# A change to a kernel

A Trainium2 kernel in raw Bass for eight cores. Each change is traced through the code before it is run; then its result is given, and at the end why.

## The kernel

This version passes the check below. Parts that the changes do not touch are left out, as marked.

~~~python
from contextlib import ExitStack
import numpy as np
import concourse.bass as bass
from concourse import mybir
F32 = mybir.dt.float32
F16 = mybir.dt.float16
BF16 = mybir.dt.bfloat16
U32 = mybir.dt.uint32
U16 = mybir.dt.uint16
ALU = mybir.AluOpType
ACT = mybir.ActivationFunctionType
AX_X = mybir.AxisListType.X
P = 128
D = 256
DH = D // P
LN_EPS = 1e-5
def wait_count(eng, sem, count):
    if count > 0:
        eng.wait_ge(sem, count)
# ... lines 20 to 34 left out
    def sb(self, name, shape, dt=F32):
        return self.stack.enter_context(self.nc.sbuf_tensor(f"{self.name}_{name}", shape, dt))
# ... lines 37 to 41 left out
def make_identities(nc, *idents):
    with Chip(nc, "ident") as c:
        zeroed = c.sem("zeroed")
        with nc.Block() as block:
            @block.gpsimd
            def _(pool):
# ... lines 48 to 50 left out
                for m in idents:
                    pool.affine_select(out=m[:], in_=m[:], compare_op=ALU.not_equal, fill=1.0,
                                       base=0, pattern=[[-1, P]], channel_multiplier=1)
def row_statistics(c, st, NT, mean, rstd, var_eps=None, x=None, x_in=None):
# ... lines 55 to 61 left out
    def statistics(dve):
# ... lines 63 to 68 left out
        dve.tensor_tensor(w[0][:], m0, m1, ALU.add)
        dve.tensor_tensor(w[1][:], m0, m1, ALU.subtract)
        dve.tensor_tensor(w[2][:], v0, v1, ALU.add)
# ... lines 72 to 74 left out
        dve.tensor_scalar(w[2][:], w[2][:], 1.0 / D, LN_EPS, ALU.mult, ALU.add)
        dve.drain()
        dve.scalar_tensor_tensor(out=w[1][:], in0=w[3][:], scalar=0.25, in1=w[2][:],
                                 op0=ALU.mult, op1=ALU.add).then_inc(var_ready, 1)
# ... lines 79 to 88 left out
def newton(dve, r, v, tmp):
# ... lines 90 to 93 left out
    dve.tensor_scalar(tmp, tmp, -0.5, 1.5, ALU.mult, ALU.add)
# ... lines 95 to 97 left out
def peer_ffn(nc, name, x, st, ident, ident16, NALL, NT, w, yT_dram, keys_dram, x_in=None):
    gamma, beta, w_q, keysT, key_inT, key_out = w
    H, K, NK, KD = 8, 8, 64, 128
    NE = NK * NK
    NJ = NE // P
    JG = 4
    NG = NJ // JG
    HK = H * K
    S = 2 * H * NK
    HM = P // 4
    MQ = P // 2 // NG
    WS = 4096.0
    KS = 64.0
# ... lines 111 to 114 left out
    with Chip(nc, name) as c:
        SPLIT_KEYS = x_in is not None
        keyin = c.sb("keyin", [P, 2, DH * NE], F16)
        keyout = c.sb("keyout", [P, 2, NJ * D], F16)
        wcp = c.sb("wcp", [P, 2, DH, S], F16)
        shift = c.sb("shift", [P, S], F16)
        shift_rows = c.sb("shift_rows", [P, P], F16)
        RT = LEAD + 1
        yTp = c.sb("yTp", [P, RT, 2, DH, P], F16)
# ... lines 124 to 128 left out
        PIECE = NJ * D // PIECES
        assert DH * NE == NJ * D
        def piece_of(buf, part, i):
            return buf[:, part, i * PIECE:(i + 1) * PIECE]
        KEYS = tuple((buf, which, part) for which, buf in enumerate((keyin, keyout)) for part in range(2))
        with Chip(nc, name + "a") as a:
            mean, rstd = a.sb("mean", [P, NALL]), a.sb("rstd", [P, NALL])
            wq = a.sb("wq", [P, 2 * H, D])
            kT = a.sb("kT", [P, 2 * H, NK])
            gb = a.sb("gb", [P, 2, DH])
            RY = 4
            y = a.sb("y", [P, RY, 2, D])
            yT = a.sb("yT", [P, RY, DH, 2, P])
            yTh = a.sb("yTh", [P, RY, 2, DH, 2, P], F16)
            wc = a.sb("wc", [P, DH, S])
            shift_wide, shift_high = a.sb("shift_wide", [P, S]), a.sb("shift_high", [P, S], F16)
# ... lines 145 to 184 left out
            with nc.Block() as block:
                @block.sync
                def _(sp):
# ... lines 188 to 201 left out
                    for buf, which, part in () if SPLIT_KEYS else KEYS:
                        sp.dma_start(buf[:, part, :], keys_dram[which, part]).then_inc(keys_there, 16)
                    for k in range(RY):
                        sp.wait_ge(stored[k], 16 * len(range(k, KEPT, RY)))
                def key_rest(dve, i):
                    dve.wait_ge(key_high, i + 1)
                    dve.scalar_tensor_tensor(out=piece_of(keyin, 1, i), in0=raw[:, i % RAW, :], scalar=KS,
                                             in1=piece_of(keyin, 0, i), op0=ALU.mult, op1=ALU.subtract
                                             ).then_inc(keys_low, 1)
                @block.gpsimd
                def _(pool):
# ... lines 213 to 215 left out
                    for i in range(PAIRS):
                        if i < KEPT:
                            pool.wait_ge(yT_ready, i + 1)
                            pool.tensor_tensor(yTh[:, i % RY, 1], yT[:, i % RY], yTh[:, i % RY, 0], ALU.subtract
                                               ).then_inc(y_low, 1)
                @block.vector
                def _(dve):
                    statistics(dve)
                    def y_pair(i, k):
                        wait_count(dve, transposed, i - RY + 1)
                        for a in range(2):
                            t = 2 * i + a
                            ins = dve.tensor_scalar(y[:, i % RY, a, :], tile_of(x, t), mean[:, one(t)], rstd[:, one(t)],
                                                    ALU.subtract, ALU.mult)
                        ins.then_inc(y_ready, 1)
                    def stats_pair(i, k):
                        dve.wait_ge(yT_ready, i + 1)
                        for h in range(DH):
                            st = bst[:, h, i, :]
                            ins = dve.bn_stats(st, yT[:, i % RY, h, :, :].rearrange("p a n -> p (a n)"))
                        ins.then_inc(stats_done, 1)
# ... lines 237 to 249 left out
                    dve.tensor_scalar(rv[:], mv[:, :, 1], 1e-5, None, ALU.add).then_inc(var_ready, 1)
# ... lines 251 to 259 left out
                    dve.tensor_tensor(xbias[:], gb[:, 1, :], rt[:], ALU.subtract)
                    dve.tensor_scalar(xscale[:], xscale[:], KS, None, ALU.mult)
                    dve.drain()
                    dve.tensor_copy(xbias_wide[:], xbias[:].unsqueeze(2).broadcast_to([P, DH, P])).then_inc(affine_ready, 1)
                    dve.wait_ge(fold_copied, 2 * DH)
                    for h in range(DH):
                        dve.wait_ge(scaled_high, h + 1)
                        dve.scalar_tensor_tensor(out=wcp[:, 1, h, :], in0=wc[:, h, :], scalar=xscale[:, h:h + 1],
                                                 in1=wcp[:, 0, h, :], op0=ALU.mult, op1=ALU.subtract)
                    dve.wait_ge(shift_copied, 2)
                    dve.tensor_tensor(shift[:], shift_wide[:], shift_high[:], ALU.subtract)
# ... lines 271 to 273 left out
                def _(pe):
# ... lines 275 to 282 left out
                    def fold(n):
# ... lines 284 to 288 left out
                        for r in range(H):
                            mm = pe.matmul(psW[:, n % 2, r * NK:(r + 1) * NK], wq[:, half * H + r, hd * P:(hd + 1) * P],
                                           kT[:, half * H + r, :], start=True, stop=True)
# ... lines 292 to 306 left out
                def _(act):
                    root(act)
                    def yT_pair(i, k):
# ... lines 310 to 313 left out
                        if i < KEPT:
                            act.activation(yTh[:, i % RY, 0].rearrange("p h a n -> p (h a n)"), psT[:, i % RY, :], ACT.Copy)
                        act.activation(yT[:, i % RY].rearrange("p h a n -> p (h a n)"), psT[:, i % RY, :], ACT.Copy
                                       ).then_inc(yT_ready, 1)
                        if SPLIT_KEYS:
                            act.wait_ge(keys_in[i % RAW], 16 * (i // RAW + 1))
                            act.activation(piece_of(keyin, 0, i), raw[:, i % RAW, :], ACT.Copy, scale=KS
# ... lines 321 to 323 left out
                    for n, pairs in enumerate(FOLDS):
                        pairs_of(act, FOLDS[n - 1] if n else 2, pairs, yT_pair)
                        act.wait_ge(folded, n + 1)
                        act.activation(wc[:, n // 2, (n % 2) * 512:(n % 2 + 1) * 512], psW[:, n % 2, :],
                                       ACT.Copy).then_inc(fold_copied, 1)
# ... lines 329 to 335 left out
                    for n in range(2):
                        act.wait_ge(shift_done, n + 1)
                        act.activation(shift_high[:, n * 512:(n + 1) * 512], psW[:, n, :], ACT.Copy, scale=KS)
                        act.activation(shift_wide[:, n * 512:(n + 1) * 512], psW[:, n, :], ACT.Copy, scale=KS
                                       ).then_inc(shift_copied, 1)
        with Chip(nc, name + "b") as b:
            sim = b.sb("sim", [P, S])
            top = b.sb("top", [P, 2 * H, K])
            topi = b.sb("topi", [P, 2 * H, K], U32)
            topf = b.sb("topf", [P, K, 2 * H], F16)
            pairs = b.sb("pairs", [P, H * K * K])
            pair = pairs[:].rearrange("p (h a b) -> p h a b", h=H, a=K)
            hot = pairs[:].bitcast(F16).rearrange("p (k n) -> p k n", k=K)
            best = b.sb("best", [P, K, H])
            pick = b.sb("pick", [P, K, H], U16)
            rank = b.sb("rank", [P, 2, HK], U16)
            ixy = b.sb("ixy", [P, 2, HK], F16)
            upper = b.sb("upper", [P, 2, HK], F16)
            expo = b.sb("expo", [P, K, H])
            ex = b.sb("ex", [P, K, H])
# ... lines 356 to 370 stand in the diff
            psO = b.ps("psO", [P, 2, 512])
            psA = b.ps("psA", [P, 2, 512])
            psS = b.ps("psS", [P, 512])
            psX = b.ps("psX", [P, 2, 512])
            psI = b.ps("psI", [P, 1024], F16)
            sims_done, sim_copied, sim_used = (
                b.sem(n) for n in ("sims_done", "sim_copied", "sim_used"))
            expo_ready, ex_ready, cat_ready, cat_turned, catT_ready = (
                b.sem(n) for n in ("expo_ready", "ex_ready", "cat_ready", "cat_turned", "catT_ready"))
            factors_ready, built, A_ready = b.sem("factors_ready"), b.sem("built"), b.sem("A_ready")
# ... lines 381 to 390 left out
                first = sum(n for at, n in SPLITS.items() if at < (t, g))
                return range(first, first + SPLITS.get((t, g), 0) if SPLIT_KEYS else first)
            def run(eng, step):
                for t in range(-LEAD, NT):
                    step(t, t // 2)
            def has(t):
                return 0 <= t < NT
            with nc.Block() as block:
# ... lines 399 to 405 stand in the diff
                            for i in splits(t, g):
                                pool.wait_ge(out_high, i + 1)
                                pool.tensor_tensor(piece_of(keyout, 1, i), G[:, i % RING, :], piece_of(keyout, 0, i),
                                                   ALU.subtract).then_inc(out_low, 1)
                    run(pool, step)
                @block.sync
                def _(sp):
                    def load_out_keys(i):
                        wait_count(sp, out_low, i - RING + 1)
                        src = key_out.rearrange("(c j) d -> c (j d)", j=NJ)
                        sp.dma_start(G[:, i % RING, :], src[:, i * PIECE:(i + 1) * PIECE]).then_inc(out_in[i % RING], 16)
                    def step(t, i, k=None):
# ... lines 418 to 425 left out
                        if SPLIT_KEYS and 0 <= t < len(KEYS):
                            buf, which, part = KEYS[t]
                            if buf is keyout:
                                sp.wait_ge(out_low, PIECES)
                            sp.dma_start(keys_dram[which, part], buf[:, part, :]).then_inc(keys_kept, 16)
# ... lines 431 to 434 left out
                def _(pe):
# ... lines 436 to 450 left out
                    def combine(t, g, k):
# ... lines 452 to 456 left out
                        for j in range(JG):
                            jj = g * JG + j
                            for n, (gp, kp) in enumerate(PASSES):
                                mm = pe.matmul(psX[:, k, 0:D], GP[:, g % RING, gp, j * P:(j + 1) * P],
                                               keyout[:, kp, jj * D:(jj + 1) * D],
                                               start=(jj == 0 and n == 0), stop=(jj == NJ - 1 and n == 2))
                        mm.then_inc(prod_used, 1)
                    def build(u, q):
                        h = q // (NG // 2)
# ... lines 466 to 475 stand in the diff
                        wait_count(pe, sim_copied, 2 * u + s)
                        cols = slice(s * 512, (s + 1) * 512)
                        for h in range(DH):
                            for n, (wp, yp) in enumerate(PASSES):
                                pe.matmul(psS[:], yTp[:, u % RT, yp, h, :], wcp[:, wp, h, cols],
                                          start=(h == 0 and n == 0), stop=False)
                        pe.matmul(psS[:], shift_rows[:], shift[:, cols], start=False, stop=True).then_inc(sims_done, 1)
                    def turn(u):
                        pe.wait_ge(cat_ready, u + 1)
                        wait_count(pe, catT_ready, u)
                        for n in range(NC):
                            mm = pe.transpose(psI[:, n * P:(n + 1) * P], cat[:, n, :, :].rearrange("p s n -> p (s n)"),
# ... lines 488 to 508 left out
                def _(act):
                    def split_high(t, g):
                        for i in splits(t, g):
                            act.wait_ge(out_in[i % RING], 16 * (i // RING + 1))
                            act.activation(piece_of(keyout, 0, i), G[:, i % RING, :], ACT.Copy, scale=KS)
                            act.activation(G[:, i % RING, :], G[:, i % RING, :], ACT.Copy, scale=KS).then_inc(out_high, 1)
                    def high(t, g):
                        act.wait_ge(prod_ready, NG * t + g + 1)
                        wait_count(act, prod_used, NG * t + g - RING + 1)
                        act.activation(GP[:, g % RING, 0, :], G[:, g % RING, :], ACT.Copy).then_inc(high_ready, 1)
                    def step(t, i, k=None):
                        k = t % 2 if k is None else k
                        u = t + LEAD
                        for g in range(NG):
# ... lines 523 to 529 left out
                                               ).then_inc(gelu_done, 1)
                            if g > 0 and has(t):
                                high(t, g - 1)
                            if g == 0 and has(t - 1):
                                high(t - 1, NG - 1)
                            if g == 2 and has(t + 2):
                                v = t + 2
                                act.wait_ge(cat_turned, v + 1)
# ... lines 538 to 544 stand in the diff
                                wait_count(act, prod_ready, NG * t)
                                dst = A[:, 1 - k, :, :].rearrange("p j (s m) -> p j s m", s=2)[:, :, :, g * MQ:(g + 1) * MQ]
                                src = psA[:, g % 2, :].rearrange("p (m s j) -> p j s m", s=2, j=NJ)
                                act.activation(dst, src, ACT.Copy, scale=PS / WS).then_inc(A_ready, 1)
                            if g == 6 and has(t + 3):
                                act.wait_ge(expo_ready, t + 4)
                                act.activation(ex[:], expo[:], ACT.Exp, scale=1 / KS).then_inc(ex_ready, 1)
                            if g in (4, 6) and has(u):
# ... lines 553 to 555 left out
                                act.activation(sim[:, half * 512:(half + 1) * 512], psS[:], ACT.Copy).then_inc(sim_copied, 1)
# ... lines 557 to 559 left out
                def _(dve):
# ... lines 561 to 563 left out
                        if g == 0:
                            dve.wait_ge(A_ready, NG * t + NG)
                        dve.tensor_tensor(G[:, g % RING, :], G[:, g % RING, :],
                                          A[:, k, g * JG:(g + 1) * JG, :].rearrange("p j n -> p (j n)"),
                                          ALU.mult).then_inc(prod_ready, 1)
                    def low(t, g):
                        dve.wait_ge(high_ready, NG * t + g + 1)
                        dve.tensor_tensor(GP[:, g % RING, 1, :], G[:, g % RING, :], GP[:, g % RING, 0, :], ALU.subtract
# ... lines 572 to 593 stand in the diff
                                if r % H == 0:
                                    dve.wait_ge(sim_copied, 2 * u + r // H + 1)
                                dve.max(top[:, r, :], sim[:, r * NK:(r + 1) * NK])
                        elif g == 1:
                            dve.drain()
                            for r in range(2 * H):
                                ins = dve.max_index(topi[:, r, :], top[:, r, :], sim[:, r * NK:(r + 1) * NK])
                            ins.then_inc(sim_used, 1)
                            dve.tensor_tensor(pair, top[:, 0:H, :].unsqueeze(3).broadcast_to([P, H, K, K]),
                                              top[:, H:2 * H, :].unsqueeze(2).broadcast_to([P, H, K, K]), ALU.add)
                        elif g == 2:
                            dve.drain()
                            dve.tensor_copy(topf[:].rearrange("p k r -> p r k"), topi[:])
                            for r in range(H):
                                dve.max(best[:, :, r], pair[:, r, :, :].rearrange("p a b -> p (a b)"))
                        elif g == 3:
                            dve.drain()
                            dve.tensor_tensor(expo[:], best[:], best[:, 0:1, :].broadcast_to([P, K, H]),
                                              ALU.subtract).then_inc(expo_ready, 1)
                            for r in range(H):
                                dve.max_index(pick[:, :, r], best[:, :, r], pair[:, r, :, :].rearrange("p a b -> p (a b)"))
                        elif g == 4:
# ... lines 616 to 619 left out
                            dve.tensor_tensor(hot, rank[:].rearrange("p a n -> p (a n)").unsqueeze(1).broadcast_to([P, K, 2 * HK]),
                                              iota8[:], ALU.is_equal)
                        elif g == 5:
                            hv = hot.rearrange("p k (a r h) -> p (k a) r h", a=2, h=H)
                            of = topf[:].rearrange("p k (a h) -> p (k a) h", a=2).unsqueeze(2).broadcast_to([P, 2 * K, K, H])
                            dve.tensor_tensor(hv, hv, of, ALU.mult)
                        elif g == 6:
                            for width in (K // 2, K // 4):
                                dve.drain()
                                dve.tensor_tensor(hot[:, 0:width], hot[:, 0:width], hot[:, width:2 * width], ALU.add)
                            dve.drain()
                            dve.tensor_tensor(ixy[:].rearrange("p a n -> p (a n)"), hot[:, 0], hot[:, 1], ALU.add)
                            dve.drain()
                            dve.tensor_scalar(upper[:, 0, :], ixy[:, 1, :], float(NJ), None, ALU.is_ge)
                            dve.tensor_scalar(upper[:, 1, :], ixy[:, 1, :], float(NJ), 1.0, ALU.is_ge, ALU.subtract)
                        else:
                            twice = lambda ap: ap.unsqueeze(1).broadcast_to([P, 2, HK])
                            dve.wait_ge(ex_ready, u + 1)
                            dve.tensor_reduce(total[:], ex[:].rearrange("p k h -> p h k"), AX_X, ALU.add)
                            dve.drain()
                            wait_count(dve, cat_turned, u)
# ... lines 641 to 647 stand in the diff
                                out=out, in0=ex[:], scalar=WS, in1=inv[:].unsqueeze(1).broadcast_to([P, K, H]),
# ... lines 649 to 658 stand in the diff
                        xt = tile_of(x, t)
                        dve.scalar_tensor_tensor(out=xt, in0=psX[:, k, 0:D], scalar=0.5 / (PS * KS), in1=xt,
                                                 op0=ALU.mult, op1=ALU.add).then_inc(x_added, 1)
                    def row_stats(t):
                        dve.bn_stats(st[:, t, :], x[:, t, :])
                    def step(t, i, k=None):
                        k = t % 2 if k is None else k
                        for g in range(NG):
# ... lines 667 to 694 left out
def moe_ffn(nc, name, x, st, ident, NT, w, tokens=None, x_stored=None):
    gate_w, gate_b, expert_w, expert_b = w
    E, KTOP = 8, 2
    SCORE_EPS, W_MIN = 1e-4, 0.1
    KS = 512.0
# ... lines 700 to 703 left out
    with Chip(nc, name) as c:
        mean, rstd = c.sb("mean", [P, NT]), c.sb("rstd", [P, NT])
        ew = c.sb("ew", [P, DH, E * D])
        ewp = c.sb("ewp", [P, 2, DH, E * D], F16)
# ... lines 708 to 711 left out
        iota = c.sb("iota", [P, E], U32)
        y = c.sb("y", [P, GT, D])
        yT = c.sb("yT", [P, 2, GT, DH, P])
        yTp = c.sb("yTp", [P, 2, 2, GT, DH, P], F16)
# ... lines 716 to 761 left out
        with nc.Block() as block:
            @block.gpsimd
            def _(pool):
                pool.iota(iota[:], [[1, E]], base=0, channel_multiplier=0).then_inc(consts, 1)
                def step(n, k):
                    for half in range(2 if has(n + 1) else 0):
                        pool.wait_ge(turn_copied, turns_before(n + 1) + half + 1)
                        tiles = slice(2 * half, 2 * half + 2)
                        pool.tensor_tensor(yTp[:, 1 - k, 1, tiles, :, :], yT[:, 1 - k, tiles, :, :],
                                           yTp[:, 1 - k, 0, tiles, :, :], ALU.subtract).then_inc(parts_ready, 1)
# ... lines 772 to 852 left out
            def _(act):
                root(act)
                def copy_tiles(n, half, k):
                    act.wait_ge(turned, turns_before(n) + half + 1)
                    tiles = slice(2 * half, 2 * half + 2)
                    act.activation(yT[:, k, tiles, :, :].rearrange("p a h n -> p (a h n)"), psT[:], ACT.Copy)
                    act.activation(yTp[:, k, 0, tiles, :, :].rearrange("p a h n -> p (a h n)"), psT[:], ACT.Copy
                                   ).then_inc(turn_copied, 1)
                def copy_comb(n):
                    act.wait_ge(turned, turns_of_comb(n) + 1)
                    wait_count(act, bias_done, 2 * n)
                    act.activation(combT[:].rearrange("e a n -> e (a n)"), psT[0:E, :], ACT.Copy
                                   ).then_inc(turn_copied, 1)
                def step(n, k):
# ... lines 867 to 869 left out
                    if n == -1:
                        act.wait_ge(w_in, 16 * (3 + DH))
                        for h in range(DH):
                            act.activation(ewp[:, 0, h, :], ew[:, h, :], ACT.Copy, scale=KS).then_inc(w_high, 1)
# ... lines 874 to 883 left out
            def _(dve):
                statistics(dve)
                def normalise(n):
                    wait_count(dve, turned, turns_before(n - 1) + 2 if n > 0 else 0)
                    for a in range(GT):
                        t = GT * n + a
                        ins = dve.tensor_scalar(y[:, a, :], tile_of(x, t), mean[:, one(t)], rstd[:, one(t)],
                                                ALU.subtract, ALU.mult)
                    ins.then_inc(y_ready, 1)
                def route_scores(n):
# ... lines 894 to 898 left out
                    dve.tensor_tensor(diff[:], score[:], big[:].unsqueeze(2).broadcast_to([P, GT, E]), ALU.subtract
                                      ).then_inc(diff_ready, 1)
                def route_weights(n, k, piece):
                    wide = lambda ap: ap.unsqueeze(2).broadcast_to([P, GT, E])
                    if piece == 0:
                        dve.wait_ge(ex_ready, n + 1)
                        dve.tensor_reduce(total[:], ex[:], AX_X, ALU.add)
# ... lines 906 to 917 left out
                    else:
                        dve.drain()
                        for q in range(KTOP):
                            dve.tensor_tensor(chosen[:, q, :, :], iota[:].unsqueeze(1).broadcast_to([P, GT, E]),
                                              besti[:, :, q:q + 1].broadcast_to([P, GT, E]), ALU.is_equal)
                        dve.tensor_reduce(total[:], two[:], AX_X, ALU.add)
# ... lines 924 to 926 left out
                        dve.tensor_tensor(chosen[:, 0, :, :], chosen[:, 0, :, :], chosen[:, 1, :, :], ALU.add)
# ... lines 928 to 931 left out
                def combine(n, u, k):
                    ep, tp = u % (E // 2), u // (E // 2)
                    for q in range(2):
# ... lines 935 to 938 left out
                        for a in range(2):
                            ta = 2 * tp + a
                            xt = tile_of(x, GT * n + ta)
                            ins = dve.scalar_tensor_tensor(out=xt, in0=psY[:, u % 2, a, q * D:(q + 1) * D],
                                                           scalar=comb[:, k, ta, e:e + 1], in1=xt,
                                                           op0=ALU.mult, op1=ALU.add)
                    ins.then_inc(duo_used, 1)
                def add_bias(n, half):
# ... lines 947 to 950 left out
                    dve.tensor_tensor(xt, psB[:], xt, ALU.add).then_inc(bias_added, 1)
                dve.wait_ge(consts, 1)
                def step(n, k):
                    if n == -1:
                        normalise(0)
                        for h in range(DH):
                            dve.wait_ge(w_high, h + 1)
                            dve.scalar_tensor_tensor(out=ewp[:, 1, h, :], in0=ew[:, h, :], scalar=KS, in1=ewp[:, 0, h, :],
                                                     op0=ALU.mult, op1=ALU.subtract).then_inc(w_split, 1)
# ... lines 960 to 986 left out
def recurrent_block(nc, name, x, st, ident, NT, SEQ, w):
    norm1, norm2, in_projT, out_projT, fcT, projT = w
    HD = 16
    CH = 64
    GT = 4
    SEG = GT * P
    NS = NT // GT
    NC = SEG // CH
# ... lines 995 to 997 left out
    KS = 512.0
    PASSES = ((0, 0), (0, 1), (1, 0))
    RES = float(1.0 / np.sqrt(2.0))
    QEPS = float(np.finfo(np.float32).eps)
    with Chip(nc, name) as c:
# ... lines 1003 to 1011 left out
        wip = c.sb("wip", [P, 2, DH, PARTS * D], F16)
        wfp = c.sb("wfp", [P, 2, DH, F], F16)
        wpp = c.sb("wpp", [P, 2, MF, D], F16)
# ... lines 1015 to 1023 left out
        h1p = c.sb("h1p", [P, 2, DH, SEG], F16)
# ... lines 1025 to 1029 left out
        chunk_end = c.sb("chunk_end", [P, DH, NC])
        prefix_end = c.sb("prefix_end", [P, DH, NC])
        state = c.sb("state", [P, DH, NC + 1])
        x1 = c.sb("x1", [P, GT, D])
        sq = c.sb("sq", [P, D])
        ms, root2, r2, r2t = (c.sb(n, [P, GT]) for n in ("ms", "root2", "r2", "r2t"))
        h2 = c.sb("h2", [P, GT, D])
        h2T = c.sb("h2T", [P, DH, SEG])
        h2p = c.sb("h2p", [P, 2, DH, SEG], F16)
        hidp = c.sb("hidp", [P, 2, MF, SEG], F16)
        PR = 3
# ... lines 1041 to 1080 left out
        with nc.Block() as block:
            @block.gpsimd
            def _(pool):
# ... lines 1084 to 1093 left out
                pool.affine_select(out=hv, in_=hv, compare_op=ALU.is_ge, fill=0.0, base=0,
                                   pattern=[[-HD, P // HD], [0, HD]], channel_multiplier=1).then_inc(consts, 1)
# ... lines 1096 to 1098 left out
                pool.affine_select(out=hv, in_=hv, compare_op=ALU.is_ge, fill=0.0, base=HD - 1,
                                   pattern=[[HD, P // HD], [0, HD]], channel_multiplier=-1).then_inc(consts, 1)
                def low_turned(src, parts, base, done):
                    for half in range(2):
                        cols = slice(2 * half * P, 2 * (half + 1) * P)
                        pool.wait_ge(turn_copied, base + half + 1)
                        pool.tensor_tensor(parts[:, 1, :, cols], src[:, :, cols], parts[:, 0, :, cols], ALU.subtract
                                           ).then_inc(done, 1)
                def step(n, k):
                    if runs(n + 2):
                        low_turned(h1T, h1p, turns_h1(n), h1_parts)
                    if runs(n - 1):
                        low_turned(h2T, h2p, turns_h2(n), h2_parts)
                        for m in range(MF):
                            pool.wait_ge(hid_high, MF * (n - 1) + m + 1)
                            pool.tensor_tensor(hidp[:, 1, m, :], hid[:, m, :], hidp[:, 0, m, :], ALU.subtract
# ... lines 1115 to 1120 left out
            def _(pe):
                pe.wait_ge(consts, 5)
                def turn(src, base, half):
                    wait_count(pe, turn_copied, base + half)
                    for hh in range(DH):
                        for b in range(2):
                            mm = pe.transpose(psT[:, (2 * hh + b) * P:(2 * hh + b + 1) * P],
                                              src[:, 2 * half + b, hh * P:(hh + 1) * P], ident[:])
# ... lines 1129 to 1201 left out
            def _(act):
# ... lines 1203 to 1206 left out
                def copy_turned(dst, parts, base, half):
                    cols = slice(2 * half * P, 2 * (half + 1) * P)
                    src = psT[:].rearrange("p (h n) -> p h n", h=DH)
                    act.wait_ge(turned, base + half + 1)
                    act.activation(dst[:, :, cols], src, ACT.Copy)
                    act.activation(parts[:, 0, :, cols], src, ACT.Copy).then_inc(turn_copied, 1)
                def mean_square(n):
                    act.wait_ge(x1_ready, n + 1)
                    for t in range(GT):
                        if t:
                            act.drain()
                        act.activation(sq[:], x1[:, t, :], ACT.Square, accum_out=ms[:, t:t + 1])
                    act.drain()
                    act.activation(root2[:], ms[:], ACT.Sqrt, bias=r_eps[:], scale=1.0 / D).then_inc(root2_ready, 1)
                def hid_parts_high(n, m):
                    act.wait_ge(emptied, fc_base(n) + m + 1)
                    act.activation(hidp[:, 0, m, :], hid[:, m, :], ACT.Copy).then_inc(hid_high, 1)
                def step(n, k):
                    if runs(n + 1):
                        wait_count(act, mixed_ready, n)
                        for m in range(TILES_P):
# ... lines 1228 to 1231 left out
                            src = psR[:, (proj_base(n) + m) % PR, :]
                            part = "qkvag"[m // DH]
                            if part in "qv":
                                ins = act.activation(dst, src, ACT.Copy, scale=1 / KS)
                            elif part == "k":
                                ins = act.activation(dst, src, ACT.Tanh, scale=1 / KS)
                            elif part == "a":
                                ins = act.activation(dst, src, ACT.Sigmoid, bias=two_bias[:], scale=1 / KS)
                            else:
                                ins = act.activation(dst, src, ACT.Sigmoid, scale=1 / KS)
                            ins.then_inc(emptied, 1)
# ... lines 1243 to 1266 left out
                    if n in (-2, -1):
                        for e, (w, parts) in enumerate(SPLIT):
                            if (e == 0) == (n == -2):
                                act.wait_ge(w_scaled, min(e + 1, 2))
                                act.activation(parts[:, 0, :, :], w, ACT.Copy, scale=KS).then_inc(w_high, 1)
                run(act, step)
            @block.vector
            def _(dve):
                statistics(dve)
                dve.tensor_scalar(t1[:], var_eps[:], -LN_EPS, None, ALU.add)
# ... lines 1277 to 1280 left out
                dve.tensor_scalar(t1[:], t3[:], 1e-6, None, ALU.add).then_inc(sq1_ready, 1)
# ... lines 1282 to 1287 left out
                def scale_weights(w, n, arrived, count):
                    dve.wait_ge(arrived, count)
# ... lines 1290 to 1296 left out
                def normalise(n):
                    wait_count(dve, turned, turns_h1(n - 3) + 2 if n > 0 else 0)
                    for b in range(GT):
                        t = GT * n + b
                        ins = dve.tensor_scalar(y[:, b, :], tile_of(x, t), mean[:, one(t)], scale1[:, one(t)],
                                                ALU.subtract, ALU.mult)
                    ins.then_inc(y_ready, 1)
                def second_norm(n):
                    dve.wait_ge(root2_ready, n + 1)
                    dve.reciprocal(r2[:], root2[:])
                    dve.tensor_scalar(r2t[:], ms[:], 1.0 / D, 1e-6, ALU.mult, ALU.add)
                    dve.drain()
                    newton(dve, r2[:], r2t[:], root2[:])
                    for b in range(GT):
                        ins = dve.tensor_scalar(h2[:, b, :], x1[:, b, :], r2[:, b:b + 1], None, ALU.mult)
                    ins.then_inc(h2_ready, 1)
# ... lines 1313 to 1318 left out
                def recurrence(n, parity):
                    five_of = FIVE[parity]
                    q, k, v, a, g = (five_of[:, part] for part in range(PARTS))
# ... lines 1322 to 1328 left out
                    dve.tensor_scalar(state[:, :, 0], state[:, :, NC], goes_on[:, one(n)], None, ALU.mult)
# ... lines 1330 to 1373 left out
                    dve.tensor_tensor(mixed[:], acc[:], v, ALU.add).then_inc(mixed_ready, 1)
                def finish(n):
# ... lines 1376 to 1378 left out
                    dve.scalar_tensor_tensor(out=xs, in0=psM[:].rearrange("p a n -> p (a n)"), scalar=RES / KS, in1=xs,
                                             op0=ALU.mult, op1=ALU.add).then_inc(mlp_added, 1)
                def first_residual(n):
# ... lines 1382 to 1388 left out
                    dve.scalar_tensor_tensor(out=x1f, in0=psX[:].rearrange("p a n -> p (a n)"), scalar=RES, in1=x1f,
                                             op0=ALU.mult, op1=ALU.add).then_inc(x1_ready, 1)
# ... lines 1391 to 1394 left out
                def split_rest(e):
                    w, parts = SPLIT[e]
                    dve.wait_ge(w_high, e + 1)
                    dve.scalar_tensor_tensor(out=parts[:, 1, :, :], in0=w, scalar=KS, in1=parts[:, 0, :, :],
                                             op0=ALU.mult, op1=ALU.subtract).then_inc(weights_ready, 1)
# ... lines 1400 to 1426 left out
def attention(nc, name, x, st, ident, identb, NB, NOWN, w, q_dram, k_dram, max_dram):
    wqk, bqk, wv, bv, woT, bo = w
    NH, HD = 16, 16
# ... lines 1430 to 1443 left out
    NG = NT // GT
# ... lines 1445 to 1447 left out
    with Chip(nc, name) as c:
        vaug = c.sb("vaug", [P, NH, NB, HD + 1])
        att = c.sb("att", [P, NH, ST, HD])
        with Chip(nc, name + "a") as a:
# ... lines 1452 to 1474 left out
            with nc.Block() as block:
# ... lines 1476 to 1492 left out
                def _(dve):
                    statistics(dve)
                    def normalise(g):
                        wait_count(dve, turned, 2 * (g - 1))
                        for q in range(GT):
                            t = g * GT + q
                            ins = dve.tensor_scalar(y[:, g % 2, q, :], x[:, t, :], mean[:, one(t)], rstd[:, one(t)],
                                                    ALU.subtract, ALU.mult)
                        ins.then_inc(y_ready, 1)
                    def values(g):
                        wide = lambda ap: ap.rearrange("p (n e) -> p n e", n=NH)
                        dve.wait_ge(v_done, g + 1)
                        for t in range(GT):
                            ins = dve.tensor_tensor(vaug[:, :, GT * g + t, 0:HD],
                                                    wide(psV[:, t // 2, (t % 2) * D:(t % 2 + 1) * D]),
                                                    wide(bv_sb[:]), ALU.add)
                        ins.then_inc(v_copied, 1)
# ... lines 1510 to 1583 left out
        with Chip(nc, name + "b") as u_:
# ... lines 1585 to 1596 left out
            SLOTS = 4
            psA = u_.ps("psA", [P, SLOTS, 512])
# ... lines 1599 to 1618 left out
            with nc.Block() as block:
# ... lines 1620 to 1651 left out
                def _(pe):
# ... lines 1653 to 1680 left out
                    def turn_max(v):
                        pe.wait_ge(m_ready, v + 1)
                        slot = free_slot(("max", v))
                        pe.transpose(psA[:, slot, 0:P // 2].bitcast(BF16), mcat[:], identb[:]).then_inc(m_turned, 1)
# ... lines 1685 to 1708 left out
                def _(act):
                    for n in steps:
                        for t in range(ST):
# ... lines 1712 to 1718 left out
                            if t == 1 and runs(n - 1):
                                act.wait_ge(pv_done, ST * n)
                                wait_count(act, o_turned, n - 1)
                                act.activation(oS[:], psO[:], ACT.Copy).then_inc(o_copied, 1)
                @block.vector
                def _(dve):
                    dve.wait_ge(consts, 1)
                    part_of = lambda j: mcat[:, j * ST:(j + 1) * ST]
                    def maxima(v):
# ... lines 1728 to 1738 left out
                        dve.tensor_tensor(part_of(2), mr[:], part_of(1), ALU.subtract).then_inc(m_ready, 1)
                    for n in steps:
                        for t in range(ST):
# ... lines 1742 to 1755 left out
                            if t == T_OUT and runs(n - 1):
# ... lines 1757 to 1759 left out
                                dve.tensor_reduce(osum[:], ov[:, :, 0:HD + 1, :], AX_X, ALU.add).then_inc(slot_read, 1)
# ... lines 1761 to 1765 left out
        with Chip(nc, name + "c") as o:
# ... lines 1767 to 1773 left out
            with nc.Block() as block:
# ... lines 1775 to 1779 left out
                def _(dve):
# ... lines 1781 to 1787 left out
                    for t in range(ST):
                        dve.wait_ge(projected, t + 1)
                        xt = x[:, NB + t, :]
                        dve.tensor_tensor(xt, psY[:, t % 2, 0:D], xt, ALU.add).then_inc(added, 1)
# ... lines 1792 to 1903 left out
    for core in range(CORES):
# ... lines 1905 to 1921 left out
~~~

## The check

Each version is built for the chip and then run in the instruction-level simulator with its race detector on. The run must end, and the outputs must be finite and agree with the reference within bounds. A version can fail by a data race, a semaphore race, a deadlock, NaN or inf, wrong values, a read of memory that it has not written, or a refusal by the build. The simulator fills memory that was never written with NaN and refuses most reads of bytes that still belong to an earlier tile.

## Change 1, to the kernel above

~~~diff
--- before.py
+++ after.py
@@ -356,15 +356,14 @@
             total = b.sb("total", [P, H])
             inv = b.sb("inv", [P, H])
             wt = b.sb("wt", [P, HK])
-            NC = 5
+            NC = 4
+            RUN = 4
             cat = b.sb("cat", [P, NC, 2, HK], F16)
-            catT = b.sb("catT", [P, 2, NC, P // 2], F16)
+            catT = b.sb("catT", [P, 2, NC, P // 2, RUN], F16)
             iota8 = b.sb("iota8", [P, K, 2 * HK], U16)
-            MI = 4
-            MB = HM // MI
-            iota64 = b.sb("iota64", [P, NK, MI], F16)
-            left = b.sb("left", [P, 2, MB, P, MI], F16)
-            right = b.sb("right", [P, 2, 2, MB, 2 * NJ, MI], F16)
+            iota128 = b.sb("iota128", [P, P], F16)
+            left = b.sb("left", [P, 2, HM, P], F16)
+            right = b.sb("right", [P, 2, 2, HM, 2 * NJ], F16)
             A = b.sb("A", [P, 2, NJ, P])
             G = b.sb("G", [P, RING, JG * P])
             GP = b.sb("GP", [P, RING, 2, JG * P], F16)
@@ -399,7 +398,7 @@
                 @block.gpsimd
                 def _(pool):
                     pool.iota(iota8[:], [[1, K], [0, 2 * HK]], base=0, channel_multiplier=0)
-                    pool.iota(iota64[:], [[1, NK], [0, MI]], base=0, channel_multiplier=0,
+                    pool.iota(iota128[:], [[1, P]], base=0, channel_multiplier=0,
                               allow_small_or_imprecise_dtypes=True).then_inc(consts, 1)
                     def step(t, i, k=None):
                         for g in range(NG):
@@ -466,10 +465,10 @@
                         pe.wait_ge(factors_ready, 2 * u + h + 1)
                         wait_count(pe, A_ready, NG * u + q - 1)
                         for n in range(MQ):
-                            mb, mi = divmod((q * MQ + n) % HM, MI)
+                            m = (q * MQ + n) % HM
                             for part in range(2):
-                                mm = pe.matmul(psA[:, q % 2, n * 2 * NJ:(n + 1) * 2 * NJ], left[:, h, mb, :, mi],
-                                               right[:, h, part, mb, :, mi], start=(part == 0), stop=(part == 1))
+                                mm = pe.matmul(psA[:, q % 2, n * 2 * NJ:(n + 1) * 2 * NJ], left[:, h, m, :],
+                                               right[:, h, part, m, :], start=(part == 0), stop=(part == 1))
                         mm.then_inc(built, 1)
                     def similarities(u, s):
                         pe.wait_ge(y_in[u % RT], 16 * (u // RT + 1))
@@ -538,7 +537,9 @@
                                 wait_count(act, factors_ready, 2 * v - 2)
                                 for s in range(2):
                                     src = psI[64 * s:64 * s + 64, 0:NC * P].rearrange("p (n s m) -> p n s m", n=NC, s=2)
-                                    ins = act.activation(catT[64 * s:64 * s + 64, k, :, :], src[:, :, s, :], ACT.Copy)
+                                    ins = act.activation(catT[64 * s:64 * s + 64, k, :, :, :],
+                                                         src[:, :, s, :].unsqueeze(3).broadcast_to([64, NC, P // 2, RUN]),
+                                                         ACT.Copy)
                                 ins.then_inc(catT_ready, 1)
                             if has(t + 1):
                                 act.wait_ge(built, NG * (t + 1) + g + 1)
@@ -572,22 +573,26 @@
                                           ).then_inc(parts_ready, 1)
                     def factors(u, h, stage, k):
                         ms = slice(h * HM, (h + 1) * HM)
-                        count = iota64[:].unsqueeze(1).broadcast_to([P, MB, NK, MI])
-                        def row(n):
-                            return catT[:, k, n, ms].rearrange("p (b i) -> p b i", i=MI).unsqueeze(2).broadcast_to([P, MB, NK, MI])
+                        def cells(ap):
+                            return ap.rearrange("p m (c r) -> p m c r", r=RUN)
+                        def count(width):
+                            return (iota128[:, 0:width].rearrange("p (c r) -> p c r", r=RUN).unsqueeze(1)
+                                    .broadcast_to([P, HM, width // RUN, RUN]))
+                        def row(n, width):
+                            return catT[:, k, n, ms, :].unsqueeze(2).broadcast_to([P, HM, width // RUN, RUN])
                         if stage == 0:
                             dve.wait_ge(catT_ready, u + 1)
                             wait_count(dve, built, NG * (u - 1) + (NG // 2) * (h + 1))
-                            dve.tensor_tensor(left[:, h, :, 0:NK, :], count, row(0), ALU.is_equal)
-                            dve.tensor_tensor(right[:, h, 0], count, row(2), ALU.is_equal)
+                            dve.tensor_tensor(cells(left[:, h]), count(P), row(0, P), ALU.is_equal)
                         elif stage == 1:
-                            dve.tensor_tensor(left[:, h, :, NK:P, :], count, row(1), ALU.is_equal)
+                            dve.tensor_tensor(cells(right[:, h, 0]), count(NK), row(1, NK), ALU.is_equal)
                         elif stage == 2:
                             dve.drain()
-                            dve.tensor_tensor(right[:, h, 1], right[:, h, 0], row(4), ALU.mult)
+                            dve.tensor_tensor(cells(right[:, h, 1]), cells(right[:, h, 0]), row(3, NK), ALU.mult)
                         else:
                             dve.drain()
-                            dve.tensor_tensor(right[:, h, 0], right[:, h, 0], row(3), ALU.mult).then_inc(factors_ready, 1)
+                            dve.tensor_tensor(cells(right[:, h, 0]), cells(right[:, h, 0]), row(2, NK), ALU.mult
+                                              ).then_inc(factors_ready, 1)
                     def picks(u, g):
                         if g == 0:
                             for r in range(2 * H):
@@ -641,7 +646,7 @@
                             dve.reciprocal(inv[:], total[:])
                             dve.scalar_tensor_tensor(out=cat[:, 0, :, :], in0=twice(ixy[:, 0, :]), scalar=2.0,
                                                      in1=twice(upper[:, 0, :]), op0=ALU.mult, op1=ALU.add)
-                            dve.scalar_tensor_tensor(out=cat[:, 2, :, :], in0=upper[:], scalar=-float(NJ),
+                            dve.scalar_tensor_tensor(out=cat[:, 1, :, :], in0=upper[:], scalar=-float(NJ),
                                                      in1=twice(ixy[:, 1, :]), op0=ALU.mult, op1=ALU.add)
                             dve.drain()
                             weighted = lambda out: dve.scalar_tensor_tensor(
@@ -649,10 +654,9 @@
                                 op0=ALU.mult, op1=ALU.mult)
                             weighted(wt[:].rearrange("p (k h) -> p k h", h=H))
                             for n in range(2):
-                                weighted(cat[:, 3, n, :].rearrange("p (k h) -> p k h", h=H))
-                            dve.tensor_scalar(cat[:, 1, :, :], cat[:, 0, :, :], -float(NK), None, ALU.add)
+                                weighted(cat[:, 2, n, :].rearrange("p (k h) -> p k h", h=H))
                             dve.drain()
-                            dve.tensor_tensor(cat[:, 4, :, :], twice(wt[:]), cat[:, 3, :, :], ALU.subtract
+                            dve.tensor_tensor(cat[:, 3, :, :], twice(wt[:]), cat[:, 2, :, :], ALU.subtract
                                               ).then_inc(cat_ready, 1)
                     def add_x(t, k):
                         dve.wait_ge(prod_used, NG * t + NG)
~~~

### Trace

1. Hunks in order.
   - Hunk 1: `NC` goes 5 to 4, `RUN = 4` is new, `catT` gains a last dim of 4, `iota64` becomes `iota128` [P,128], and `left`/`right` become [P,2,32,128] and [P,2,2,32,64].
   - Hunk 2: Pool's iota fills `iota128` and keeps `consts`.
   - Hunk 3: the `build` operands are indexed by one `m`.
   - Hunk 4: ACT copies psI into `catT` with a broadcast.
   - Hunk 5: `factors` is rewritten in four stages, with rows renumbered.
   - Hunks 6 and 7: `cat` rows 0, 1, 2, 3, and the old subtract-64 row is removed.

2. Constants. H=K=8, NK=64, HK=64, NE=4096, NJ=32, NG=8, HM=32, MQ=8. `right` has last dim 2*NJ = 64 = NK, and `count(NK)` also has width 64, so the two widths agree.

3. Space.
   - `left` holds 2*32*128 = 8192 halves, against 2*8*128*4 = 8192 before. `right` also stays at 8192.
   - `iota` goes from 512 B to 256 B and `cat` from 1280 B to 1024 B.
   - `catT` goes from 2*5*64*2 = 1280 B to 2*4*64*4*2 = 4096 B.
   - The net growth is 2304 B per partition. The sizes of `x`, RING and LEAD are in lines left out, so no total can be formed. This stays a small residual risk.

4. Does `iota128` hold the right numbers before the first read? `pattern=[[1, P]]` with base 0 and multiplier 0 gives 0..127 in every partition. Integers to 127 are exact in fp16, and the `allow_small_or_imprecise_dtypes=True` flag remains. The increment on `consts` sits on this iota, the same place as before. DVE's wait on it in this block is in a line left out that the diff does not change. The fill covers all 128 columns, which is everything `count(P)` and `count(NK)` read.

5. `cat` rows: who writes each row and who reads it? Row 0 is `2*ixy0 + upper0`, where `upper[:,0]` is 0 or 1. With ixy0 in 0..63 it runs over 0..127. Row 1 is ixy1 - 32*upper. For s=0 that gives ixy1 or ixy1-32. For s=1, upper is -1 or 0, giving ixy1+32 or ixy1. The s=0 values therefore lie in 0..31 and the s=1 values in 32..63. Row 2 is the fp16 weight for n=0,1. Row 3 is `twice(wt) - cat[:,2]`. All four rows are written, and no reader of row 4 is printed.

6. Ordering inside the last picks group. The removed tensor_scalar read `cat[:,0]` after a drain, and nothing remaining needs that read. `wt` and row 2 are written by `weighted`, then `dve.drain()`, then row 3 is computed and increments `cat_ready`. Rows 0 and 1 were written before an even earlier drain. `wait_count(dve, cat_turned, u)` still precedes the first `cat` write, so PE's transposes of the previous rows are over.

7. The transpose. `for n in range(NC)` now makes four transposes into psI[:, 0:512] in fp16, 1024 B within one 2 KiB bank. Each output has 128 elements, even and word-aligned, so the paired-slot rule of the Trainium skill's PSUM page does no harm. A transpose of 2-byte elements overwrites and never accumulates, so clearing the bits loses nothing. Input `cat[:, n]` is [P, (s n)=128]. psI partition 64s+j then holds slot j of copy s, and column m holds the token.

8. The ACT copy. `psI[64*s:64*s+64, 0:512]` viewed as (n=4, s=2, m=64), then `src[:, :, s, :]`, is [64,4,64]. `unsqueeze(3)` and the broadcast give [64,4,64,4], with steps 128, 1 and 0. The destination `catT[64s.., k, :, :, :]` is [64,4,64,4]. The shapes match. There are three free dims, and start partitions 0 and 64 on both sides. A step of 0 on a read is ordinary, and a 2-byte PSUM read is allowed. Both halves together write all 128 partitions and every r, so `row` reads no unwritten byte. Token s*64+m lands on partition half s, as `build` expects.

9. Slot reuse of `catT`. For v=2, ACT waits `factors_ready` >= 2*2-2 = 2, both halves of u=0, the last user of slot 0. For v=5 it waits for 8, which covers u=0..3 and so slot 1's last user u=3. For v=0 the count is -2, no wait, on a fresh slot. psI is reused only after `wait_count(pe, catT_ready, u)`, and `catT_ready` is on the s=1 copy. ACT is in order and the s=0 copy is ahead of it.

10. Stage 0 shapes.
    - `cells(left[:, h])` turns [P,32,128] into [P,32,32,4].
    - `count(P)` turns [P,128] into [P,32,4], then [P,1,32,4], then a broadcast to [P,32,32,4].
    - `row(0,P)`: `catT[:, k, 0, ms, :]` is [P,32,4], unsqueezed to [P,32,1,4] and broadcast to [P,32,32,4].

    Does `row` exceed the 3-D patterns of TENSOR_TENSOR? Its steps are 4, 0, 1, exactly three free dims, so it fits. All inputs start at partition 0, so there is no quadrant mismatch.
    Value: element m, 4c+r is (4c+r == catT[m,r]), and all four r copies are equal. That is one-hot at 0..127, the same as the old pair of halves (row 0 for 0..63, row 0 minus 64 for 64..127).

11. Stages 1 to 3 on `right`. With width 64, each operand is [P,32,16,4]. Stage 1 writes part 0 as the one-hot of row 1. Stage 2 drains and writes part 1 = one-hot * row 3, the low weight. Stage 3 drains and scales part 0 in place by row 2, the high weight, over an identical access pattern. Stage 2's read of part 0 is over before stage 3's write because of the drain. The renumbering 2→1, 3→2, 4→3 is consistent in all three places.

12. Write-after-read against PE. Stage 0 waits `built` >= 8(u-1)+4(h+1). At u=0 that is nonpositive (-4, 0). At u=1 it is 4 for h=0 and 8 for h=1. Build q increments once, and q=0..3 use h=0, so the wait covers every reader of `left[:, h]` and `right[:, h]`. The write of `right` has moved to stage 1, behind that same wait on the in-order queue.

13. Read-after-write into PE. `factors_ready` is on stage 3 only. The `left` write of stage 0 and part 1 of stage 2 both lie before drains. PE waits 2u+h+1, for example 1 for u=0,h=0 and 2 for h=1.

14. `build` indices. q=0: m=0..7. q=3: m=24..31. q=4: h=1, m=(32..39)%32 = 0..7. q=7: 24..31. `left[:, h, m, :]` is [128,128] and `right[:, h, part, m, :]` is [128,64], both contiguous. The output is 64 columns at n*64, up to 512 fp32, one bank. The start/stop pair over the parts is unchanged, each group closing before the next opens. ACT later reads psA as `(m s j)`, with 8*2*32 = 512, which agrees with the column order s*32+j in row 1.

15. Stale names. `iota64`, `MI` and `MB` have no printed use after the change. Left-out lines are stated to be untouched, so they should carry none. `RUN` differs from the function `run` and is read only in the new lines.

16. Weighing. No fault was found. The riskiest new access is the broadcast ACT copy into the widened `catT`, read back by `row`. The [64,NC,64,RUN] shapes and the wait for `catT_ready` close it. What remains is the 2304 B growth against an unknown total. The forecast is a pass.

Verdict before the run: it passes the check (chance of passing: 88 in 100).

### Result

The version passed the check. It also gave the right result on a Trainium2 chip.

## Why change 1 passed

A near version failed with a data race:

~~~text
RaceCondition: Single-core race (core 0)
READ(peer0b_inv) without proper synchronization with prior op WRITE(peer0b_inv) which is DVE instruction #203, but this READ is only synchronized with DVE instructions through #202.
Prior Instruction I-18809 : DVE Reciprocal out=[dt.float32@peer0b_inv_set:[[8, 128], [1, 8]]] in=[dt.float32@peer0b_total_set:[[8, 128], [1, 8]]] 
[cut]
~~~

From that version to this one:

~~~diff
--- before.py
+++ after.py
@@ -649,4 +649,5 @@
                             dve.scalar_tensor_tensor(out=cat[:, 1, :, :], in0=upper[:], scalar=-float(NJ),
                                                      in1=twice(ixy[:, 1, :]), op0=ALU.mult, op1=ALU.add)
+                            dve.drain()
                             weighted = lambda out: dve.scalar_tensor_tensor(
                                 out=out, in0=ex[:], scalar=WS, in1=inv[:].unsqueeze(1).broadcast_to([P, K, H]),
~~~

The place that the near version shows to hang on one line is the DVE chain that fills `cat`. `dve.reciprocal(inv[:], total[:])` writes `inv`. Two writes of `cat` rows 0 and 1 follow, and then `weighted` reads `inv` to form `wt` and row 2.

All of this runs on one engine. The Trainium skill's page "VectorE: DVE Perf Modes" says that the automatic pipeline flush does not make a same-engine read after write safe. The code's explicit `dve.drain()` before `weighted` supplies the order.

The near version lacks exactly that line. Its message names the Reciprocal as DVE instruction #203, while the READ of `peer0b_inv` is synchronised only through #202. The reader is likely the first `weighted`, the one into `wt`, as the message is cut before naming it. The change removes the old subtract-64 row but keeps this drain, and also the later one that protects row 3's read of `wt` and `cat[:, 2, :, :]`.

The widened `catT` holds as well. The `[64, NC, P // 2, RUN]` source matches its destination, `catT_ready` orders the first read, and `factors_ready` guards slot reuse. Each operand of the rewritten `factors` keeps to three free dims. The pass and the right chip result are both reported. The near version on a chip was not run.

The trace in hindsight. The forecast was right. Steps 8 to 12 carried it: the `catT` shapes, `factors_ready` of 2 at v=2 and 8 at v=5, and the `built` waits of 4 and 8 at u=1 all recount.

Step 6 is incomplete: it follows rows 0 to 3 and `wt` through the drains but never asks when `inv` becomes readable. The first of the drains it mentions is the very one whose absence raced in the near version. Step 16 names the ACT copy as riskiest instead.

Step 3's doubt over 2304 B of growth is settled by the build. Step 4 leaned on a left-out wait for `consts`, and step 15 on left-out lines holding no stale name; the pass is consistent with both.

To carry over. When instructions are removed or renumbered in a same-engine DVE chain, list every operand of each remaining reader, small ones such as a reciprocal included, and find the drain or wait between its writer and that read.
